# Second-layer FFN: up and gate products moved from single F32 matmuls to three-term F32R matmuls on split high and low operands, with the rotated weights and the transposed activations split as they leave PSUM

A Trainium2 kernel in raw Bass, reviewed for correctness before it was run.

## The reference

~~~python
import numpy as np
import jax
import jax.numpy as jnp
def _softmax(x, axis=-1):
    return jax.nn.softmax(x, axis=axis)
def _gelu(x):
    return jax.nn.gelu(x, approximate=True)
def _silu(x):
    return jax.nn.silu(x)
def _sigmoid(x):
    return jax.nn.sigmoid(x)
def _layernorm(x, axis=-1, eps=1e-05):
    m = jnp.mean(x, axis=axis, keepdims=True)
    v = jnp.var(x, axis=axis, keepdims=True)
    return (x - m) / jnp.sqrt(v + eps)
def _scatter_add(tgt, idx, src, axis=0):
    return tgt.at[idx].add(src)
def _segment_sum(src, seg, n):
    return jax.ops.segment_sum(src, seg, n)
kernel_name = 'mk_seq_preln_d2_jaxref_r8_9b059a'
def setup_inputs(seed: int=0):
    np.random.seed(seed)
    _w = jnp.asarray
    def _L0_attn_setup():
        import jax, jax.numpy as jnp
        import numpy as np
        B, S, D = (2, 256, 256)
        H = 16
        HD = D // H
        key = jax.random.key(seed)
        k1, k2, k3, k4, k5 = jax.random.split(key, 5)
        x = jax.random.normal(k1, (B, S, D), dtype=jnp.bfloat16)
        W_qkv = (jax.random.normal(k2, (D, 3 * D), dtype=jnp.float32) * (1.0 / np.sqrt(D))).astype(jnp.bfloat16)
        b_qkv = (jax.random.normal(k3, (3 * D,), dtype=jnp.float32) * 0.02).astype(jnp.bfloat16)
        W_out = (jax.random.normal(k4, (D, D), dtype=jnp.float32) * (1.0 / np.sqrt(D))).astype(jnp.bfloat16)
        b_out = (jax.random.normal(k5, (D,), dtype=jnp.float32) * 0.02).astype(jnp.bfloat16)
        return {'x': x, 'W_qkv': W_qkv, 'b_qkv': b_qkv, 'W_out': W_out, 'b_out': b_out}
    _L0_attn_in = _L0_attn_setup()
    def _L0_ffn_setup():
        import jax, jax.numpy as jnp
        import numpy as np
        TOP_K = 2
        key = jax.random.key(seed)
        k1, k2, k3, k4, k5 = jax.random.split(key, 5)
        B, S, H, O, E = (2, 128, 256, 256, 8)
        hidden_states = jax.random.normal(k1, (B, S, H), dtype=jnp.float32)
        router_w = jax.random.normal(k2, (O * E, H), dtype=jnp.float32) * 0.02
        router_b = jnp.zeros((O * E,), dtype=jnp.float32)
        expert_w = jax.random.normal(k3, (E, O, H), dtype=jnp.float32) * 0.02
        expert_b = jnp.zeros((E, O), dtype=jnp.float32)
        return {'hidden_states': hidden_states, 'router_w': router_w, 'router_b': router_b, 'expert_w': expert_w, 'expert_b': expert_b}
    _L0_ffn_in = _L0_ffn_setup()
    def _L1_attn_setup():
        import jax, jax.numpy as jnp
        import numpy as np
        import math
        B, S, H, Dh, Dr, HID, C = (2, 256, 16, 128, 64, 256, 64)
        def _linear(x, w, b):
            return x @ w.T + b
        def _rope(x):
            d = x.shape[-1]
            s = x.shape[2]
            inv_freq = 1.0 / 10000.0 ** (jnp.arange(0, d, 2, dtype=jnp.float32) / d)
            sinusoid = jnp.arange(s, dtype=jnp.float32)[:, None] * inv_freq[None, :]
            sin, cos = (jnp.sin(sinusoid), jnp.cos(sinusoid))
            x1 = x[..., 0::2]
            x2 = x[..., 1::2]
            rot = jnp.stack([x1 * cos - x2 * sin, x1 * sin + x2 * cos], axis=-1)
            return rot.reshape(x.shape)
        key = jax.random.key(seed)
        ks = jax.random.split(key, 9)
        sc = 0.02
        return {'x': jax.random.normal(ks[0], (B, S, HID), jnp.float32), 'd_kv_w': jax.random.normal(ks[1], (C, HID), jnp.float32) * sc, 'd_kv_b': jnp.zeros((C,), jnp.float32), 'u_k_w': jax.random.normal(ks[2], (H * Dh, C), jnp.float32) * sc, 'u_k_b': jnp.zeros((H * Dh,), jnp.float32), 'u_v_w': jax.random.normal(ks[3], (H * Dh, C), jnp.float32) * sc, 'u_v_b': jnp.zeros((H * Dh,), jnp.float32), 'd_q_w': jax.random.normal(ks[4], (C, HID), jnp.float32) * sc, 'd_q_b': jnp.zeros((C,), jnp.float32), 'u_q_w': jax.random.normal(ks[5], (H * Dh, C), jnp.float32) * sc, 'u_q_b': jnp.zeros((H * Dh,), jnp.float32), 'qr_w': jax.random.normal(ks[6], (H * Dr, C), jnp.float32) * sc, 'qr_b': jnp.zeros((H * Dr,), jnp.float32), 'out_w': jax.random.normal(ks[7], (HID, H * Dh), jnp.float32) * sc, 'out_b': jnp.zeros((HID,), jnp.float32)}
    _L1_attn_in = _L1_attn_setup()
    def _L1_ffn_setup():
        import jax, jax.numpy as jnp
        import numpy as np
        HIDDEN = 256
        INTER = 1024
        SCALE = 64.0
        def fwht(x):
            orig_shape = x.shape
            n = orig_shape[-1]
            x = x.reshape(-1, n)
            h = 1
            while h < n:
                x = x.reshape(-1, n // (2 * h), 2, h)
                a, b = (x[:, :, 0, :], x[:, :, 1, :])
                x = jnp.stack([a + b, a - b], axis=2).reshape(-1, n)
                h *= 2
            return (x / jnp.sqrt(jnp.asarray(n, x.dtype))).reshape(orig_shape)
        key = jax.random.key(seed)
        ks = jax.random.split(key, 8)
        inp = jax.random.normal(ks[0], (4, 256, HIDDEN), dtype=jnp.float32)
        SU_ug = jnp.where(jax.random.bernoulli(ks[1], 0.5, (HIDDEN,)), 1.0, -1.0).astype(jnp.float32)
        SU_dp = jnp.where(jax.random.bernoulli(ks[2], 0.5, (INTER,)), 1.0, -1.0).astype(jnp.float32)
        Wscale_ug = jax.random.uniform(ks[3], (2 * INTER,), jnp.float32, 0.5, 1.5)
        Wscale_dp = jax.random.uniform(ks[4], (HIDDEN,), jnp.float32, 0.5, 1.5)
        W_up = jax.random.normal(ks[5], (INTER, HIDDEN), dtype=jnp.float32) * 0.02
        W_gate = jax.random.normal(ks[6], (INTER, HIDDEN), dtype=jnp.float32) * 0.02
        W_down = jax.random.normal(ks[7], (HIDDEN, INTER), dtype=jnp.float32) * 0.02
        return {'input': inp, 'SU_ug': SU_ug, 'SU_dp': SU_dp, 'Wscale_ug': Wscale_ug, 'Wscale_dp': Wscale_dp, 'W_up': W_up, 'W_gate': W_gate, 'W_down': W_down}
    _L1_ffn_in = _L1_ffn_setup()
    _d = {'L0_attn_x': _L0_attn_in['x'], 'L0_attn_W_qkv': _L0_attn_in['W_qkv'], 'L0_attn_b_qkv': _L0_attn_in['b_qkv'], 'L0_attn_W_out': _L0_attn_in['W_out'], 'L0_attn_b_out': _L0_attn_in['b_out'], 'L0_ffn_router_w': _L0_ffn_in['router_w'], 'L0_ffn_router_b': _L0_ffn_in['router_b'], 'L0_ffn_expert_w': _L0_ffn_in['expert_w'], 'L0_ffn_expert_b': _L0_ffn_in['expert_b'], 'L1_attn_d_kv_w': _L1_attn_in['d_kv_w'], 'L1_attn_d_kv_b': _L1_attn_in['d_kv_b'], 'L1_attn_u_k_w': _L1_attn_in['u_k_w'], 'L1_attn_u_k_b': _L1_attn_in['u_k_b'], 'L1_attn_u_v_w': _L1_attn_in['u_v_w'], 'L1_attn_u_v_b': _L1_attn_in['u_v_b'], 'L1_attn_d_q_w': _L1_attn_in['d_q_w'], 'L1_attn_d_q_b': _L1_attn_in['d_q_b'], 'L1_attn_u_q_w': _L1_attn_in['u_q_w'], 'L1_attn_u_q_b': _L1_attn_in['u_q_b'], 'L1_attn_qr_w': _L1_attn_in['qr_w'], 'L1_attn_qr_b': _L1_attn_in['qr_b'], 'L1_attn_out_w': _L1_attn_in['out_w'], 'L1_attn_out_b': _L1_attn_in['out_b'], 'L1_ffn_SU_ug': _L1_ffn_in['SU_ug'], 'L1_ffn_SU_dp': _L1_ffn_in['SU_dp'], 'L1_ffn_Wscale_ug': _L1_ffn_in['Wscale_ug'], 'L1_ffn_Wscale_dp': _L1_ffn_in['Wscale_dp'], 'L1_ffn_W_up': _L1_ffn_in['W_up'], 'L1_ffn_W_gate': _L1_ffn_in['W_gate'], 'L1_ffn_W_down': _L1_ffn_in['W_down']}
    _x0 = _d['L0_attn_x']
    _d['L0_attn_x'] = jax.random.normal(jax.random.fold_in(jax.random.key(seed), 1), (1, 2048, 256), dtype=_x0.dtype)
    del _x0
    return _d
def reference(L0_attn_x, L0_attn_W_qkv, L0_attn_b_qkv, L0_attn_W_out, L0_attn_b_out, L0_ffn_router_w, L0_ffn_router_b, L0_ffn_expert_w, L0_ffn_expert_b, L1_attn_d_kv_w, L1_attn_d_kv_b, L1_attn_u_k_w, L1_attn_u_k_b, L1_attn_u_v_w, L1_attn_u_v_b, L1_attn_d_q_w, L1_attn_d_q_b, L1_attn_u_q_w, L1_attn_u_q_b, L1_attn_qr_w, L1_attn_qr_b, L1_attn_out_w, L1_attn_out_b, L1_ffn_SU_ug, L1_ffn_SU_dp, L1_ffn_Wscale_ug, L1_ffn_Wscale_dp, L1_ffn_W_up, L1_ffn_W_gate, L1_ffn_W_down):
    def _L0_attn_ref(x, W_qkv, b_qkv, W_out, b_out):
        import jax, jax.numpy as jnp
        import numpy as np
        B, S, D = (2, 256, 256)
        H = 16
        HD = D // H
        n_batch, n_tokens, _ = x.shape
        qkv = x @ W_qkv + b_qkv
        q, k, v = jnp.split(qkv, 3, axis=-1)
        q_h = q.reshape(n_batch, n_tokens, H, HD).transpose(0, 2, 1, 3)
        k_h = k.reshape(n_batch, n_tokens, H, HD).transpose(0, 2, 1, 3)
        v_h = v.reshape(n_batch, n_tokens, H, HD).transpose(0, 2, 1, 3)
        scale = jnp.asarray(np.sqrt(HD), dtype=x.dtype)
        coef = jnp.einsum('bhqd,bhkd->bhqk', q_h, k_h) / scale
        causal = jnp.tril(jnp.ones((n_tokens, n_tokens), dtype=bool))
        coef = jnp.where(causal[None, None], coef, jnp.asarray(-jnp.inf, dtype=coef.dtype))
        attn = jax.nn.softmax(coef, axis=-1)
        att_h = jnp.einsum('bhqk,bhkd->bhqd', attn, v_h)
        att = att_h.transpose(0, 2, 1, 3).reshape(n_batch, n_tokens, D)
        return att @ W_out + b_out
    def _L0_ffn_ref(hidden_states, router_w, router_b, expert_w, expert_b):
        import jax, jax.numpy as jnp
        import numpy as np
        TOP_K = 2
        B, S, H = hidden_states.shape
        E, O, _ = expert_w.shape
        T = B * S
        h = hidden_states.reshape(T, H)
        logits = (h @ router_w.T + router_b).reshape(T, O, E)
        probs = jax.nn.softmax(logits.astype(jnp.float32), axis=-1)
        w, sel = jax.lax.top_k(probs, TOP_K)
        w = w / jnp.sum(w, axis=-1, keepdims=True)
        w = w.astype(h.dtype)
        t_idx = jnp.arange(T)[:, None, None]
        c = jnp.zeros((T, E), dtype=h.dtype).at[t_idx, sel].add(w)
        expert_out = jnp.einsum('th,eoh->teo', h, expert_w) + expert_b[None, :, :]
        final = jnp.einsum('te,teo->to', c, expert_out)
        return final.reshape(B, S, O)
    def _L1_attn_ref(x, d_kv_w, d_kv_b, u_k_w, u_k_b, u_v_w, u_v_b, d_q_w, d_q_b, u_q_w, u_q_b, qr_w, qr_b, out_w, out_b):
        import jax, jax.numpy as jnp
        import numpy as np
        import math
        B, S, H, Dh, Dr, HID, C = (2, 256, 16, 128, 64, 256, 64)
        def _linear(x, w, b):
            return x @ w.T + b
        def _rope(x):
            d = x.shape[-1]
            s = x.shape[2]
            inv_freq = 1.0 / 10000.0 ** (jnp.arange(0, d, 2, dtype=jnp.float32) / d)
            sinusoid = jnp.arange(s, dtype=jnp.float32)[:, None] * inv_freq[None, :]
            sin, cos = (jnp.sin(sinusoid), jnp.cos(sinusoid))
            x1 = x[..., 0::2]
            x2 = x[..., 1::2]
            rot = jnp.stack([x1 * cos - x2 * sin, x1 * sin + x2 * cos], axis=-1)
            return rot.reshape(x.shape)
        b, s, _ = x.shape
        kv_c = _linear(x, d_kv_w, d_kv_b)
        k_c = _linear(kv_c, u_k_w, u_k_b).reshape(b, s, H, Dh)
        k_r = _linear(kv_c, qr_w, qr_b).reshape(b, s, H, Dr)
        v = _linear(kv_c, u_v_w, u_v_b).reshape(b, s, H, Dh)
        q_c_lat = _linear(x, d_q_w, d_q_b)
        q_c = _linear(q_c_lat, u_q_w, u_q_b).reshape(b, s, H, Dh)
        q_r = _linear(q_c_lat, qr_w, qr_b).reshape(b, s, H, Dr)
        q_r = _rope(q_r.transpose(0, 2, 1, 3)).transpose(0, 2, 1, 3)
        k_r = _rope(k_r.transpose(0, 2, 1, 3)).transpose(0, 2, 1, 3)
        q = jnp.concatenate([q_c, q_r], axis=-1)
        k = jnp.concatenate([k_c, k_r], axis=-1)
        scale = 1.0 / math.sqrt(Dh + Dr)
        scores = jnp.einsum('bqhd,bkhd->bhqk', q, k) * scale
        probs = jax.nn.softmax(scores, axis=-1)
        ctx = jnp.einsum('bhqk,bkhd->bqhd', probs, v).reshape(b, s, H * Dh)
        return _linear(ctx, out_w, out_b)
    def _L1_ffn_ref(input, SU_ug, SU_dp, Wscale_ug, Wscale_dp, W_up, W_gate, W_down):
        import jax, jax.numpy as jnp
        import numpy as np
        HIDDEN = 256
        INTER = 1024
        SCALE = 64.0
        def fwht(x):
            orig_shape = x.shape
            n = orig_shape[-1]
            x = x.reshape(-1, n)
            h = 1
            while h < n:
                x = x.reshape(-1, n // (2 * h), 2, h)
                a, b = (x[:, :, 0, :], x[:, :, 1, :])
                x = jnp.stack([a + b, a - b], axis=2).reshape(-1, n)
                h *= 2
            return (x / jnp.sqrt(jnp.asarray(n, x.dtype))).reshape(orig_shape)
        n = SU_ug.shape[0]
        x = input.reshape(-1, n)
        x = fwht(x * SU_ug) / SCALE
        x_up = x @ W_up.T * (Wscale_ug[:INTER] * SCALE)
        x_gate = x @ W_gate.T * (Wscale_ug[INTER:] * SCALE)
        x = jax.nn.silu(x_gate) * x_up
        x = fwht(x * SU_dp) / SCALE
        x = x @ W_down.T * (Wscale_dp * SCALE)
        return x.reshape(input.shape)
    x = L0_attn_x
    x = x + _L0_attn_ref(_layernorm(x, axis=-1), L0_attn_W_qkv, L0_attn_b_qkv, L0_attn_W_out, L0_attn_b_out)
    x = x + _L0_ffn_ref(_layernorm(x, axis=-1), L0_ffn_router_w, L0_ffn_router_b, L0_ffn_expert_w, L0_ffn_expert_b)
    x = x + _L1_attn_ref(_layernorm(x, axis=-1), L1_attn_d_kv_w, L1_attn_d_kv_b, L1_attn_u_k_w, L1_attn_u_k_b, L1_attn_u_v_w, L1_attn_u_v_b, L1_attn_d_q_w, L1_attn_d_q_b, L1_attn_u_q_w, L1_attn_u_q_b, L1_attn_qr_w, L1_attn_qr_b, L1_attn_out_w, L1_attn_out_b)
    x = x + _L1_ffn_ref(_layernorm(x, axis=-1), L1_ffn_SU_ug, L1_ffn_SU_dp, L1_ffn_Wscale_ug, L1_ffn_Wscale_dp, L1_ffn_W_up, L1_ffn_W_gate, L1_ffn_W_down)
    return x
_drawn_inputs = setup_inputs
def setup_inputs(seed=0):
    import zlib
    import numpy as np
    out = dict(_drawn_inputs(seed))
    spreads = {'L0_ffn_router_b': (0.0, 0.1),
     'L0_ffn_expert_b': (0.0, 0.1),
     'L1_attn_d_kv_b': (0.0, 0.1),
     'L1_attn_u_k_b': (0.0, 0.1),
     'L1_attn_u_v_b': (0.0, 0.1),
     'L1_attn_d_q_b': (0.0, 0.1),
     'L1_attn_u_q_b': (0.0, 0.1),
     'L1_attn_qr_b': (0.0, 0.1),
     'L1_attn_out_b': (0.0, 0.1)}
    factors = {}
    for name, (base, spread) in spreads.items():
        noise = np.random.default_rng([zlib.crc32(name.encode()), seed]).standard_normal(out[name].shape)
        drawn = base * np.exp(spread * noise) if base else spread * noise
        out[name] = jnp.asarray(drawn.astype(out[name].dtype))
    for name, factor in factors.items():
        out[name] = (out[name] * factor).astype(out[name].dtype)
    return out
~~~

## The kernel before

This version passed the check below.

Parts that the change does not touch are left out, as marked.

~~~python
from contextlib import ExitStack
import concourse.bass as bass
from concourse import mybir
F32 = mybir.dt.float32
BF16 = mybir.dt.bfloat16
F32R = mybir.dt.float32r
ACT = mybir.ActivationFunctionType
ALU = mybir.AluOpType
AX_X = mybir.AxisListType.X
P = 128
BANK = 512
EPS = 1e-5
MASKED = -1e30
class Signal:
    def __init__(self, sem):
        self.sem, self.n, self.trip, self.per = sem, 0, None, 0
    def by(self, ins, step=1):
        ins.then_inc(self.sem, step)
        self.n += step
        return self.n
    def lift(self, eng):
        eng.sem_inc(self.sem, 1)
# ... lines 23 to 31 left out
def decoder_two_layers(nc, x_in, wq0, bq0, wk0, bk0, wv, bv, wout, bout, rwT, ewT, eb3, c_pick,
# ... lines 33 to 35 left out
    T, D = x_in.shape[1], x_in.shape[2]
    NT, KD, NB = T // P, D // P, T // BANK
    NH = 16
    HD = 16
    E, O = 8, D
    C = 64
    DH = 128
    INTER = wupT.shape[1]
    NI = INTER // P
    pe, dve, act, pool, sp = nc.tensor, nc.vector, nc.scalar, nc.gpsimd, nc.sync
    top = ExitStack()
    def sb(ctx, name, shape, dt=F32):
        return ctx.enter_context(nc.sbuf_tensor(name, shape, dt))
    def signal(name):
        return Signal(top.enter_context(nc.semaphore(name)))
    with top:
        psS = top.enter_context(nc.psum_tensor("psS", [P, 4 * BANK], F32))
        psT = [top.enter_context(nc.psum_tensor(f"psT{i}", [P, BANK], F32)) for i in range(2)]
        psO = top.enter_context(nc.psum_tensor("psO", [P, BANK], F32))
        psP = top.enter_context(nc.psum_tensor("psP", [P, BANK], F32))
# ... lines 56 to 94 left out
        def layernorm(x, h):
# ... lines 96 to 106 left out
            for t in range(NT):
                s_h.by(dve.tensor_scalar(h[:, t, :], x[:, t, :], mv[:, t, 0:1], rstd[:, t:t + 1],
                                         ALU.subtract, ALU.mult))
        def to_features(h, hT, idn, dt):
            per = 4 if dt == F32 else 8
            first = s_h.n - NT
            jobs = [(t, k) for k in range(KD) for t in range(NT)]
            freed = [(s_ev, s_ev.n), (s_eva, s_eva.n)]
            for g in range(len(jobs) // per):
                bank = psT[g % 2][:, :] if dt == F32 else psTb[g % 2]
                freed[g % 2][0].wait(pe, freed[g % 2][1])
                for n, (t, k) in enumerate(jobs[g * per:(g + 1) * per]):
                    s_h.wait(pe, first + t + 1)
                    ins = pe.transpose(bank[:, n * P:(n + 1) * P], h[:, t, k * P:(k + 1) * P], idn)
                s_mm.by(ins)
                t0, k0 = jobs[g * per]
                dst = hT[:, k0, t0 * P:(t0 + per) * P]
                if g % 2:
                    s_mm.wait(act)
                    freed[1] = (s_eva, s_eva.by(act.copy(dst, bank[:, 0:per * P])))
                else:
                    s_mm.wait(dve)
                    freed[0] = (s_ev, s_ev.by(dve.tensor_copy(dst, bank[:, 0:per * P])))
            s_eva.wait(pe)
            s_ev.wait(pe)
        first_layer = ExitStack()
        pmax = sb(top, "pmax", [P, 4])
# ... lines 134 to 137 left out
        EO = E * O
# ... lines 139 to 142 left out
        with ExitStack() as L:
# ... lines 144 to 147 left out
            PAIRS, W = NH // 2, HD + 1
# ... lines 149 to 174 left out
            N = ExitStack()
# ... lines 176 to 211 left out
            for t in range(NT):
                bank = (psO, psP)[t % 2]
                s_ev.wait(pe, freed[t % 2])
                for k in range(KD):
                    ins = pe.matmul(bank[:, 0:D], hAT[:, k, t * P:(t + 1) * P], wv_s[:, k, :],
                                    start=(k == 0), stop=(k == KD - 1))
                s_mm.by(ins)
                s_mm.wait(dve)
                freed[t % 2] = s_ev.by(dve.tensor_tensor(vtok[:, t, :, 0:HD], bank[:, 0:D].rearrange("p (h d) -> p h d", d=HD),
                                                         bv_s[:, :].rearrange("p (h d) -> p h d", d=HD), ALU.add))
            s_ev.wait(pe)
            s_ev.wait(pool)
            s_wp = signal("s_wp")
            s_vp = signal("s_vp")
# ... lines 226 to 256 left out
            def project(c, what, par):
# ... lines 258 to 269 left out
                else:
                    for h, rows in enumerate(half):
                        s_qk0.by(act.activation(qA[rows, c % 2, h, :], psP[rows, :], ACT.Identity, bias=b_p[rows, 0:1],
                                                scale=HD ** -0.5))
            def maxima(c, par, after, par_after):
                ready = s_qk0.n
                n = 0
                for r in range(4):
                    for h in range(2):
                        for j in range(c + 1):
                            w = BANK if j < c else (r + 1) * P
                            x = tok["bankA"]
                            bank = psT[x]
                            tok["bankA"] = 1 - x
                            s_ma.wait(pe, tok["freeA"][x])
# ... lines 285 to 308 left out
            def finish_shift():
                c, tok["unfinished"] = tok["unfinished"], None
                cols = slice(c * BANK, (c + 1) * BANK)
                s_nx.wait(pe)
                s_qk0.wait(pe)
# ... lines 314 to 319 left out
                s_qk0.wait(dve, tok["q_at"][c])
                s_qc.by(dve.tensor_copy(qB[:, :, cols], qA[:, c % 2, :, :]))
                s_ns.wait(pool)
                s_qc.wait(pool)
                for h, rows in enumerate((slice(32, 64), slice(96, P))):
                    own_steps()
                    s_sh.by(pool.tensor_tensor(qB[rows, h, cols].rearrange("p (r q) -> p r q", r=4),
                                               nmT[rows, None, :].broadcast_to([32, 4, P]), blocks[rows, :, :], ALU.mult))
                tok["shift"][c] = s_sh.n
            def exponentials0(par, c, h, u):
# ... lines 330 to 356 left out
            def weighted(pair, par, c, h, u, done):
# ... lines 358 to 373 left out
                s_no.wait(act)
                s_ob.by(act.copy(sums[:, h, 4 * c:4 * c + 4, :], psO[:, 0:4 * W].rearrange("p (r w) -> p r w", w=W)))
                if c == 3:
                    s_ob.wait(dve)
                    link(dve.reciprocal(rs[:, h, :], sums[:, h, :, HD]))
                    s_no.by(dve.tensor_tensor(ctx0[:, :, bass.ds((pair * 2 + h) * HD, HD)], sums[:, h, :, 0:HD],
                                              rs[:, h, :, None].broadcast_to([P, NT, HD]), ALU.mult))
            tok = {"bankA": 0, "freeA": [s_ma.n - 1, s_ma.n], "bankB": 0, "unfinished": None,
                   "used": [s_sb.n] * 4, "shift": [0] * 4, "pb": [s_pb.n - 1, s_pb.n], "q_at": [s_qk0.n] * 4}
# ... lines 383 to 397 left out
            PT = sb(L, "PT0", [P, 2, 4 * 3 * BANK + 10 * P], BF16)
# ... lines 399 to 405 left out
            with nc.Fori(0, PAIRS // 2) as two:
# ... lines 407 to 410 left out
                for par in range(2):
# ... lines 412 to 423 left out
                    for c in range(4):
                        for h in range(2):
                            for q, _ in enumerate(exponentials0(par, c, h, u)):
                                if job >= 3:
                                    next(steps, None)
# ... lines 429 to 445 left out
            for k in range(KD):
                for g in range(NT // 8):
                    s_ev.wait(pe)
                    for m in range(8):
                        ins = pe.transpose(psTb[0][:, m * P:(m + 1) * P], ctx0[:, g * 8 + m, k * P:(k + 1) * P], identb[:, :])
                    s_mm.by(ins)
                    s_mm.wait(dve)
                    s_ev.by(dve.tensor_copy(ctx0T[:, k, g * 8 * P:(g + 1) * 8 * P], psTb[0]))
            s_ev.wait(pe)
            freed = [s_ev.n] * 2
            for t in range(NT):
                bank = (psO, psP)[t % 2]
                s_ev.wait(pe, freed[t % 2])
                for k in range(KD):
                    ins = pe.matmul(bank[:, 0:D], ctx0T[:, k, t * P:(t + 1) * P], wout_s[:, k, :],
                                    start=(k == 0), stop=(k == KD - 1))
                s_mm.by(ins)
                s_mm.wait(dve)
                link(dve.tensor_tensor(x2[:, t, :], bank[:, 0:D], bout_s[:, :], ALU.add))
                freed[t % 2] = s_ev.by(dve.tensor_tensor(x1[:, t, :], x2[:, t, :], x1[:, t, :], ALU.add))
            s_ev.wait(dve)
            nc.all_engine_barrier()
        with ExitStack() as L:
# ... lines 469 to 485 left out
            layernorm(x1, hB)
            to_features(hB, hBT, identb[:, :], BF16)
            def products(bank, t, parts, q, cols):
                for s in range(3):
                    for k in range(KD):
                        pe.matmul(bank, hBT[:, k, t * P:(t + 1) * P], parts[s][:, k, cols],
                                  start=(s == 0 and k == 0), stop=False)
                return pe.matmul(bank, pick[:, q, :], b3[:, cols], start=False, stop=True)
            def logits(t):
                s_lc.wait(pe)
                for j in range(4):
                    s_lg.by(products(psS[:, j * BANK:(j + 1) * BANK], t, rw3, 0, slice(j * BANK, (j + 1) * BANK)))
            def take_logits(t):
# ... lines 499 to 501 left out
                for j in range(4):
                    s_lg.wait(act, 4 * t + j + 1)
                    s_lc.by(act.copy(Lg[:, t % 2, 2 * j:2 * j + 2, :],
                                     psS[:, j * BANK:(j + 1) * BANK].rearrange("p (e o) -> p e o", o=O)))
            def experts(t):
                s_mix.wait(pe)
                s_xs.wait(pe)
                for j, bank in enumerate((psT[0], psT[1], psO, psP)):
                    s_ex.by(products(bank[:, :], t, ew3, 1, slice(j * BANK, (j + 1) * BANK)))
            def best_pairs(t):
# ... lines 512 to 517 left out
            def best_two(t):
# ... lines 519 to 526 left out
                s_sig.wait(dve)
                s_gap.by(dve.tensor_tensor(gap[:, :], best, second, ALU.subtract))
                s_gap.wait(act)
                act.activation(w12[:, b, 0, :], gap[:, :], ACT.Tanh, scale=0.5)
                s_sig.by(act.activation(w12[:, b, 1, :], gap[:, :], ACT.Sigmoid, scale=-1.0))
                s_gap.wait(pool)
                s_e2.wait(pool)
# ... lines 534 to 536 left out
                for m in range(2):
                    s_e2.wait(pool)
                    s_e2.by(pool.tensor_tensor(sel[:, b, :, m, :], Lg[:, b, :, :],
                                               two[:, b, m:m + 1, :].broadcast_to([P, E, O]), ALU.subtract))
            def weigh(t):
                b = t % 2
                s_sig.wait(dve)
                s_e2.wait(dve)
                for m in range(2):
                    ins = dve.scalar_tensor_tensor(out=sel[:, b, :, m, :], in0=sel[:, b, :, m, :], scalar=0.0,
                                                   in1=w12[:, b, m:m + 1, :].broadcast_to([P, E, O]), op0=ALU.is_ge, op1=ALU.mult)
                s_mu.by(ins)
                s_mu.wait(act)
                s_mix.wait(act)
                for e in range(E):
                    weights = sel[:, b, e, :, :].rearrange("p s o -> p (s o)")
                    s_cs.by(act.activation(weights, weights, ACT.Copy, accum_out=csum[:, b, e:e + 1]))
            def combine(t):
                b = t % 2
                s_cs.wait(dve)
                for e in range(E // 2):
                    s_ex.wait(dve, 4 * t + e // 2 + 1)
                    prev = x1[:, t, :] if e == 0 else x2[:, t, :]
                    ins = dve.scalar_tensor_tensor(out=x2[:, t, :], in0=psT[e // 2][:, (e % 2) * O:(e % 2 + 1) * O],
                                                   scalar=csum[:, b, e:e + 1], in1=prev, op0=ALU.mult, op1=ALU.add)
                    if e < E // 2 - 1:
                        link(ins)
                s_mp.wait(act)
                s_cs.wait(act)
                for e in range(E // 2, E):
                    bank = (psO, psP)[e // 2 - 2]
                    s_ex.wait(act, 4 * t + e // 2 + 1)
                    s_xs.by(act.activation(scaled[:, e - E // 2, :], bank[:, (e % 2) * O:(e % 2 + 1) * O], ACT.Copy,
                                           scale=csum[:, b, e:e + 1]))
                s_mix.by(ins)
                s_mix.wait(pool)
# ... lines 573 to 597 left out
        with ExitStack() as L:
            SLOTS = NH + 1
            SCALE = float(DH + C) ** -0.5
# ... lines 601 to 604 left out
            BT = sb(L, "BT", [P, SLOTS, D])
# ... lines 606 to 612 left out
            with ExitStack() as N:
# ... lines 614 to 627 left out
                load(s_load3, bq_s[:, :], bq)
                for r, src in enumerate((qr1T, qr2T)):
                    for half in (rotary, latent):
                        load(s_load3, qr_s[r][half, :, :], src)
                for r, src in enumerate((br1, br2)):
                    for half in (rotary, latent):
                        load(s_load3, br[r][half, 0:NH], src)
# ... lines 635 to 646 left out
                s_load2.wait(dve)
                to_features(hC, hCT, ident[:, :], F32)
                for j in range(NB):
                    for k in range(KD):
                        ins = pe.matmul(psS[:, j * BANK:(j + 1) * BANK], dlat_s[:, k, :], hCT[:, k, j * BANK:(j + 1) * BANK],
                                        start=(k == 0), stop=(k == KD - 1))
                s_mm.by(ins)
                s_mm.wait(dve)
                link(dve.tensor_scalar(latf, psS[:, :], blat_s[:, 0:1], None, ALU.add))
                link(dve.tensor_copy(lat_hi[:, :], latf))
                link(dve.tensor_tensor(lat_lo[:, :], latf, lat_hi[:, :].bitcast(F32), ALU.subtract))
                s_dve.wait(pe)
                for g in range(NT // 4):
                    s_ev.wait(pe)
                    for m in range(4):
                        ins = pe.transpose(psT[0][:, m * P:(m + 1) * P], latf[:, (4 * g + m) * P:(4 * g + m + 1) * P], ident[:, :])
                    s_mm.by(ins)
                    s_mm.wait(dve)
                    kv = psT[0][:, :].rearrange("p (m c) -> p m c", c=P)[:, :, C:2 * C]
                    link(dve.tensor_copy(kv_both[:, 4 * g:4 * g + 4, 0:C], kv))
                    s_ev.by(dve.tensor_tensor(kv_both[:, 4 * g:4 * g + 4, C:2 * C], kv,
                                              kv_both[:, 4 * g:4 * g + 4, 0:C].bitcast(F32), ALU.subtract))
                for h in range(NH):
                    bank, eng, copy, sig = ((psO, dve, dve.tensor_copy, s_ev), (psT[1], act, act.copy, s_eva))[h % 2]
                    sig.wait(pe)
                    s_mm.by(pe.matmul(bank[0:C, 0:D], uv_s[:, h, :], outw_s[:, h, :], start=True, stop=True))
                    s_mm.wait(eng)
                    copy(BT[0:C, h + 1, :], bank[0:C, 0:D])
                    sig.by(copy(BT[C:2 * C, h + 1, :], bank[0:C, 0:D]))
                link(dve.memset(BT[:, 0, :], 0.0))
                for h in range(NH):
                    ins = pe.matmul(psP[:, 0:D], buv_s[:, h:h + 1].broadcast_to([P, P]), outw_s[:, h, :],
                                    start=(h == 0), stop=(h == NH - 1))
                s_mm.by(ins)
                s_mm.wait(dve)
                link(dve.tensor_tensor(outb_s[:, :], psP[:, 0:D], outb_s[:, :], ALU.add))
                for t in range(NT):
# ... lines 684 to 687 left out
                for r in range(2):
                    dve.tensor_scalar(qr_s[r][rotary, :, :], qr_s[r][rotary, :, :], SCALE, None, ALU.mult)
                    link(dve.tensor_scalar(br[r][rotary, 0:NH], br[r][rotary, 0:NH], SCALE, None, ALU.mult))
                    link(dve.tensor_copy(qr_hi[r][:, 0:NH, :], qr_s[r][:, :, :]))
                    link(dve.tensor_tensor(qr_lo[r][:, 0:NH, :], qr_s[r][:, :, :], qr_hi[r][:, 0:NH, :].bitcast(F32), ALU.subtract))
                s_eva.wait(pe)
                s_ev.wait(pe)
                for g in range(2):
                    bank = psT[g]
                    for m in range(8):
                        ins = pe.matmul(bank[0:C, m * C:(m + 1) * C], uq_s[:, 8 * g + m, :], uk_s[:, 8 * g + m, :],
                                        start=True, stop=True)
                    s_mm.by(ins)
                    s_mm.wait(dve)
                    heads = slice(8 * g, 8 * g + 8)
                    src = bank[0:C, :].rearrange("p (h c) -> p h c", c=C)
                    link(dve.tensor_copy(fold_hi[:, heads, :], src))
                    link(dve.tensor_tensor(fold_lo[:, heads, :], src, fold_hi[:, heads, :].bitcast(F32), ALU.subtract))
                s_dve.wait(pe)
                for h in range(NH):
                    ins = pe.matmul(psP[0:C, h:h + 1], uk_s[:, h, :], bq_s[:, h:h + 1], start=True, stop=True)
                s_mm.by(ins)
                s_mm.wait(dve)
                link(dve.memset(beta[:, :], 0.0))
                link(dve.tensor_copy(beta[latent, 0:NH], psP[0:C, 0:NH]))
                link(dve.tensor_scalar(beta[latent, 0:NH], beta[latent, 0:NH], SCALE, None, ALU.mult))
                for row in (beta, *br):
                    dve.tensor_copy(row[:, NH:SLOTS], row[:, 0:1])
# ... lines 716 to 732 left out
            cT = sb(L, "cT", [P, P])
            part = sb(L, "part", [P, D])
            s_wt = signal("s_wt")
            s_pj = signal("s_pj")
# ... lines 737 to 747 left out
            for w in (*wr_hi, *wr_lo):
                link(dve.tensor_scalar(w[:, :], ident[:, :], 0.0, None, ALU.mult))
            s_dve.wait(pool)
            for sig, eng in ((s_wt, pool), (s_qk, pool), (s_pj, pe), (s_op, pe), (s_pd, dve), (s_m0, dve), (s_hi, act),
# ... lines 752 to 770 left out
            def project(piece, slot, b):
                j, kind = divmod(piece, 3)
                cols = slice(j * BANK, (j + 1) * BANK)
                s_aa.wait(pe)
                s_pa.wait(pe)
                s_pd.wait(pe)
                s_wt.wait(pe)
                if kind < 2:
                    pe.matmul(psP[:, :], wr_lo[kind][:, :], lat_hi[:, cols], start=True, stop=False)
                    pe.matmul(psP[:, :], wr_hi[kind][:, :], lat_lo[:, cols], start=False, stop=False)
                    s_pj.by(pe.matmul(psP[:, :], wr_hi[kind][:, :], lat_hi[:, cols], start=False, stop=True))
                else:
                    pe.matmul(psP[:, :], fl[:, :, :].rearrange("p a n -> p (a n)"), lat_hi[0:C, cols], start=True, stop=False)
                    pe.matmul(psP[:, :], fh[:, :, :].rearrange("p a n -> p (a n)"), lat_lo[0:C, cols], start=False, stop=False)
                    s_pj.by(pe.matmul(psP[:, :], fh[:, :, :].rearrange("p a n -> p (a n)"), lat_hi[0:C, cols], start=False, stop=True))
            def read_piece(piece, slot, b):
                j, kind = divmod(piece, 3)
                cols = slice(j * BANK, (j + 1) * BANK)
                eng = dve if kind < 2 else act
                s_pj.wait(eng)
                s_qk.wait(eng, tok["read"][eng])
                if kind < 2:
                    s_pd.by(dve.scalar_tensor_tensor(out=rot[kind][:, :], in0=psP[:, :], scalar=br[kind][:, slot],
                                                     in1=trig[:, kind, cols], op0=ALU.add, op1=ALU.mult))
                else:
                    s_wt.wait(act)
                    act.activation(whole[latent, :], psP[latent, :], ACT.Identity, bias=beta_h[latent, 0:1], scale=SCALE)
                    s_sc.wait(act)
                    s_pa.by(act.activation(qk_hi[b][latent, 0, cols], psP[latent, :], ACT.Identity, bias=beta_h[latent, 0:1],
                                           scale=SCALE))
                if kind == 0:
                    return
# ... lines 803 to 807 left out
                if kind == 1:
                    for m, rows in enumerate((rotary, latent)):
                        hi, lo = qk_hi[b][rotary, m, cols], qk_lo[b][rotary, m, cols]
                        for dst in (hi, whole[rotary, :]):
                            s_qk.wait(pool)
                            s_qk.by(pool.tensor_tensor(dst, rot[0][rows, :], rot[1][rows, :], ALU.add))
                        s_qk.wait(pool)
                        s_qk.by(pool.tensor_tensor(lo, whole[rotary, :], hi.bitcast(F32), ALU.subtract))
                else:
                    s_qk.by(pool.tensor_tensor(qk_lo[b][latent, 0, cols], whole[latent, :],
                                               qk_hi[b][latent, 0, cols].bitcast(F32), ALU.subtract))
                tok["read"][eng] = s_qk.n
            tok = {"read": {dve: s_qk.n, act: s_qk.n}}
# ... lines 821 to 837 left out
            def exponentials(n, half):
                p = n % 2
                if half == 0:
                    s_nm.wait(act)
                    s_tr.wait(act, tok["tr"])
                    s_rd.wait(act, tok["rd"])
                cols = slice(half * 2 * BANK, (half + 1) * 2 * BANK)
                tok["exp"][half] = s_exp.by(act.activation(prob[:, p, cols], psS[:, cols], ACT.Exp, bias=nmax[:, p:p + 1],
                                                           scale=1.0, accum_out=den[:, p, half:half + 1]))
            def turn(n, g):
                bank = psT[g % 2][:, :]
                s_exp.wait(pe, tok["exp_now"][g // 2])
                s_lo.wait(pe, tok["lo"][g % 2])
                for m in range(4):
                    ins = pe.transpose(bank[:, m * P:(m + 1) * P], prob[:, n % 2, (4 * g + m) * P:(4 * g + m + 1) * P],
                                       ident[:, :])
                tok["turned"][g] = s_tr.by(ins)
            def high(g):
                s_tr.wait(act, tok["turned"][g])
                s_pv.wait(act, tok["pv"][g])
                tok["hi"][g] = s_hi.by(act.copy(probT[:, 4 * g:4 * g + 4, 0:P],
                                                psT[g % 2][:, :].rearrange("p (m q) -> p m q", q=P)))
            def low(g):
                s_hi.wait(dve, tok["hi"][g])
                src = psT[g % 2][:, :].rearrange("p (m q) -> p m q", q=P)
                tok["lo"][g % 2] = tok["low"][g] = s_lo.by(
                    dve.tensor_tensor(probT[:, 4 * g:4 * g + 4, P:2 * P], src,
                                      probT[:, 4 * g:4 * g + 4, 0:P].bitcast(F32), ALU.subtract))
            def context(g):
                s_lo.wait(pe, tok["low"][g])
# ... lines 868 to 881 left out
            def output(n, slot):
# ... lines 883 to 889 left out
                s_ac.wait(act)
                s_aa.by(act.activation(part[:, :], psP[:, 0:D], ACT.Copy, scale=rden[:, p:p + 1]))
                s_aa.wait(pool)
                s_qk.wait(pool)
                s_wt.wait(pool)
                s_ac.wait(pool)
                s_ac.by(pool.tensor_tensor(x2[:, i, :], x2[:, i, :], part[:, :], ALU.add))
            def step(n, this, before, nxt):
                i = n % NT
# ... lines 899 to 931 left out
                if i == 0:
                    take_weights(nxt)
            first = slice(0, 1)
            take_weights(first)
            for piece in range(12):
                project(piece, first, 0)
                read_piece(piece, first, 0)
            for bank in psT:
                s_ct.by(dve.memset(bank[:, :], 0.0))
            for part_of in range(2):
                s_lo.by(dve.tensor_scalar(probT[:, :, part_of * P:(part_of + 1) * P], ident[:, None, :].broadcast_to([P, NT, P]),
                                          0.0, None, ALU.mult))
            s_rd.by(dve.memset(rden[:, :], 0.0))
            s_lo.wait(dve)
            s_rd.wait(dve)
            s_ct.wait(dve)
            tok.update(exp=[s_exp.n] * 2, tr=s_tr.n, rd=s_rd.n, turned=[0] * 4, low=[s_lo.n] * 4, lo=[s_lo.n] * 2,
                       hi=[0, 0, s_hi.n - 1, s_hi.n], pv=[0] * 4)
            context(0)
            context(1)
            for j in range(NB):
                scores(0, j)
                if j % 2:
                    half_max(0, j // 2)
            row_max(0)
            exponentials(0, 0)
            exponentials(0, 1)
            signals = (s_sc, s_exp, s_nm, s_pv, s_dve, s_tr, s_wt, s_pj, s_pd, s_pa, s_qk, s_m0, s_hi, s_lo, s_rd, s_ct,
                       s_op, s_aa, s_ac)
            PER_TILE = {s_sc: NB, s_exp: 2, s_nm: 1, s_pv: 4, s_dve: 1, s_tr: 4, s_m0: 2, s_hi: 4, s_lo: 4, s_rd: 1, s_ct: 1,
                        s_op: 1, s_aa: 1, s_ac: 1}
            PER_HEAD = {s_wt: 11, s_pj: 3 * NB, s_pd: 2 * NB, s_pa: NB, s_qk: 7 * NB}
            with nc.Fori(0, NH // 2) as pair:
                for sig in signals:
                    sig.enter(pair, 2 * NT * PER_TILE[sig] if sig in PER_TILE else 2 * PER_HEAD[sig])
                for n in range(2 * NT):
                    slot = [bass.ds(pair * 2 + n // NT + more, 1) for more in range(2)]
                    step(n, before=slot[0], this=slot[1], nxt=slot[1])
                for sig in signals:
                    sig.leave(NH // 2)
            tok["hi"] = [0, 0, s_hi.n - 1, s_hi.n]
            low(2)
            low(3)
            context(2)
            context(3)
            take_context()
            output(2 * NT - 1, slice(NH, NH + 1))
            s_ac.wait(dve)
            nc.all_engine_barrier()
        with ExitStack() as L:
            hD = sb(L, "hD", [P, NT, D])
            hDT = sb(L, "hDT", [P, KD, T])
            had = sb(L, "had", [P, 2, P])
            wug = sb(L, "wug", [P, 2, KD, INTER])
            wdn = sb(L, "wdn", [P, NI, D])
            wugH = sb(L, "wugH", [P, 2, KD, INTER])
            wdnH = sb(L, "wdnH", [P, NI, D])
            su1 = sb(L, "su1", [P, KD])
            su2 = sb(L, "su2", [P, NI])
            wsc = sb(L, "wsc", [P, 2, NI])
            wsd = sb(L, "wsd", [P, D])
            y = sb(L, "y", [P, NI, BANK])
            sg = sb(L, "sg", [P, 2, BANK])
            ot = sb(L, "ot", [P, 2, D])
            s_load4 = signal("s_load4")
            s_had = signal("s_had")
            load(s_load4, had[:, :, :], c_had.rearrange("s p n -> p s n"))
            for u, w in enumerate((wupT, wgateT)):
                load(s_load4, wug[:, u, :, :], w.rearrange("(k p) n -> p k n", p=P))
            load(s_load4, wdn[:, :, :], wdownT.rearrange("(k p) n -> p k n", p=P))
            load(s_load4, su1[:, :], su_ug)
            load(s_load4, su2[:, :], su_dp)
            load(s_load4, wsc[:, :, :], ws_ug)
            load(s_load4, wsd[:, :], broadcast(ws_dp))
            layernorm(x2, hD)
            s_load4.wait(pe)
            s_load4.wait(dve)
            s_load4.wait(act)
            s_load4.wait(pool)
            link(dve.tensor_scalar(su1[:, :], su1[:, :], float(D) ** -0.5, None, ALU.mult))
            s_dve.wait(act)
            link(dve.tensor_scalar(wsd[:, :], wsd[:, :], float(INTER) ** -0.5, None, ALU.mult))
            def minus(a, b):
                return bin(a & b).count("1") % 2
            freed, n = [s_eva.n] * 4, 0
            for u in range(2):
                for k in range(KD):
                    for c in range(INTER // BANK):
                        bank = psS[:, (n % 4) * BANK:(n % 4 + 1) * BANK]
                        s_eva.wait(pe, freed[n % 4])
                        cols = slice(c * BANK, (c + 1) * BANK)
                        for g in range(KD):
                            ins = pe.matmul(bank, had[:, minus(k, g), :], wug[:, u, g, cols], start=(g == 0), stop=(g == KD - 1))
                        s_mm.by(ins)
                        s_mm.wait(act)
                        freed[n % 4] = s_eva.by(act.activation(wugH[:, u, k, cols], bank, ACT.Copy, scale=su1[:, k:k + 1]))
                        n += 1
            src, dst, h = wdn, wdnH, 1
            while h < NI:
                a, o = (w[:, :, :].rearrange("p (b two h) n -> p b two (h n)", two=2, h=h) for w in (src, dst))
                for side, op in enumerate((ALU.add, ALU.subtract)):
                    s_had.wait(pool)
                    s_had.by(pool.tensor_tensor(o[:, :, side, :], a[:, :, 0, :], a[:, :, 1, :], op))
                src, dst, h = dst, src, 2 * h
            to_features(hD, hDT, ident[:, :], F32)
            s_had.wait(pe)
            freed = [s_ev.n] * 2
            for i in range(NI):
                bank = (psO, psP)[i % 2]
                s_ev.wait(pe, freed[i % 2])
                s_mm.by(pe.matmul(bank[:, 0:D], had[:, 0, :], src[:, i, :], start=True, stop=True))
                s_mm.wait(dve)
                freed[i % 2] = s_ev.by(dve.scalar_tensor_tensor(out=dst[:, i, :], in0=bank[:, 0:D], scalar=su2[:, i:i + 1],
                                                                in1=wsd[:, :], op0=ALU.mult, op1=ALU.mult))
            wdnH = dst
            s_ev.wait(pe)
            for c in range(NB):
                toks = slice(c * BANK, (c + 1) * BANK)
                for m in range(NI):
                    b = m % 2
                    up, gate = psS[:, (2 * b) * BANK:(2 * b + 1) * BANK], psS[:, (2 * b + 1) * BANK:(2 * b + 2) * BANK]
                    s_lc.wait(pe, max(s_lc.n - 1, 0))
                    for u, bank in enumerate((up, gate)):
                        for k in range(KD):
                            ins = pe.matmul(bank, wugH[:, u, k, m * P:(m + 1) * P], hDT[:, k, toks],
                                            start=(k == 0), stop=(k == KD - 1))
                    s_lg.by(ins)
                    s_lg.wait(act)
                    s_lc.wait(act, max(s_lc.n - 1, 0))
                    s_sig.by(act.activation(sg[:, b, :], gate, ACT.Silu, scale=wsc[:, 1, m:m + 1]))
                    s_sig.wait(dve)
                    if m == 0:
                        s_ex.wait(dve)
                    s_lc.by(dve.scalar_tensor_tensor(out=y[:, m, :], in0=up, scalar=wsc[:, 0, m:m + 1], in1=sg[:, b, :],
                                                     op0=ALU.mult, op1=ALU.mult))
                s_lc.wait(pe)
                for q in range(BANK // P):
                    t = c * (BANK // P) + q
                    bank = (psO, psP)[t % 2]
                    s_mix.wait(pe, max(s_mix.n - 1, 0))
                    for m in range(NI):
                        ins = pe.matmul(bank[:, 0:D], y[:, m, q * P:(q + 1) * P], wdnH[:, m, :], start=(m == 0), stop=(m == NI - 1))
                    s_ex.by(ins)
                    s_ex.wait(dve)
                    if t >= 2:
                        s_store.wait(dve)
                    s_mix.by(dve.tensor_tensor(ot[:, t % 2, :], bank[:, 0:D], x2[:, t, :], ALU.add))
                    s_mix.wait(sp)
                    s_store.by(sp.dma_start(out[0, t * P:(t + 1) * P, :], ot[:, t % 2, :]), 16)
            s_store.wait(sp)
def kernel(**inputs):
    import numpy as np
    import concourse.bacc as bacc
    from concourse.bass_utils import run_bass_kernel_spmd as run
    a = {k: np.asarray(v) for k, v in inputs.items()}
    T, D = a["L0_attn_x"].shape[1:]
    NH, HD, C, DH, E = 16, 16, 64, 128, 8
    lay = {}
    lay["x"] = a["L0_attn_x"]
    W, b = a["L0_attn_W_qkv"], a["L0_attn_b_qkv"]
    pairs = list(range(NH // 2)) + [0]
    for name, w, b1 in (("q", W[:, 0:D], b[0:D]), ("k", W[:, D:2 * D], b[D:2 * D])):
        cols = np.zeros((D, NH // 2, 2, 64), w.dtype)
        cols[..., 0:HD] = w.reshape(D, NH // 2, 2, HD)
        rows = np.zeros((NH // 2, 2, 64), w.dtype)
        rows[..., 0:HD] = b1.reshape(NH // 2, 2, HD)
        if name == "k":
            rows[..., 32:36] = 1
        lay["w" + name] = cols.reshape(D, NH // 2, P)[:, pairs]
        lay["b" + name + "0"] = rows.reshape(NH // 2, P)[pairs].T
    lay["wv"], lay["bv"] = W[:, 2 * D:], b[2 * D:]
# ... lines 1103 to 1130 left out
    lay["wdownT"] = a["L1_ffn_W_down"].T
    lay["ident"] = np.eye(P, dtype=np.float32)
    lay["mask"] = np.triu(np.full((P, P), MASKED, np.float32), 1)
    blocks = np.zeros((2, 64, 4, P), W.dtype)
# ... lines 1135 to 1146 left out
    for name, v in lay.items():
        v = np.ascontiguousarray(v)
        arrays[f"in_{name}"] = v
        args.append(nc.dram_tensor(f"in_{name}", v.shape, mybir.dt.from_np(v.dtype), kind="ExternalInput").ap())
    out = nc.dram_tensor("out_x", (1, T, D), F32, kind="ExternalOutput").ap()
# ... lines 1152 to 1155 left out
~~~

## The change

The up and gate products of the last FFN are to run as F32R matmuls while keeping close to full fp32 accuracy. Each operand is stored as a rounded high part and a residual low part. ScalarE writes the high part from PSUM and VectorE subtracts it from the same PSUM bank to get the low part. Each output bank then accumulates low×high, high×low and high×high over both K tiles, and the tiny low×low term is dropped.

~~~diff
--- before.py
+++ after.py
@@ -979,13 +979,13 @@
             s_ac.wait(dve)
             nc.all_engine_barrier()
         with ExitStack() as L:
             hD = sb(L, "hD", [P, NT, D])
-            hDT = sb(L, "hDT", [P, KD, T])
+            hDT = [sb(L, f"hDT{q}", [P, KD, T], F32R) for q in range(2)]
             had = sb(L, "had", [P, 2, P])
             wug = sb(L, "wug", [P, 2, KD, INTER])
             wdn = sb(L, "wdn", [P, NI, D])
-            wugH = sb(L, "wugH", [P, 2, KD, INTER])
+            wugH = [sb(L, f"wugH{q}", [P, 2, KD, INTER], F32R) for q in range(2)]
             wdnH = sb(L, "wdnH", [P, NI, D])
             su1 = sb(L, "su1", [P, KD])
             su2 = sb(L, "su2", [P, NI])
             wsc = sb(L, "wsc", [P, 2, NI])
@@ -1012,29 +1012,46 @@
             s_dve.wait(act)
             link(dve.tensor_scalar(wsd[:, :], wsd[:, :], float(INTER) ** -0.5, None, ALU.mult))
             def minus(a, b):
                 return bin(a & b).count("1") % 2
-            freed, n = [s_eva.n] * 4, 0
+            freed, n = [s_ev.n] * 4, 0
             for u in range(2):
                 for k in range(KD):
                     for c in range(INTER // BANK):
                         bank = psS[:, (n % 4) * BANK:(n % 4 + 1) * BANK]
-                        s_eva.wait(pe, freed[n % 4])
+                        s_ev.wait(pe, freed[n % 4])
                         cols = slice(c * BANK, (c + 1) * BANK)
                         for g in range(KD):
                             ins = pe.matmul(bank, had[:, minus(k, g), :], wug[:, u, g, cols], start=(g == 0), stop=(g == KD - 1))
                         s_mm.by(ins)
                         s_mm.wait(act)
-                        freed[n % 4] = s_eva.by(act.activation(wugH[:, u, k, cols], bank, ACT.Copy, scale=su1[:, k:k + 1]))
+                        s_eva.by(act.activation(wugH[0][:, u, k, cols], bank, ACT.Copy, scale=su1[:, k:k + 1]))
+                        s_eva.wait(dve)
+                        freed[n % 4] = s_ev.by(dve.scalar_tensor_tensor(out=wugH[1][:, u, k, cols], in0=bank,
+                                                                        scalar=su1[:, k:k + 1],
+                                                                        in1=wugH[0][:, u, k, cols].bitcast(F32),
+                                                                        op0=ALU.mult, op1=ALU.subtract))
                         n += 1
             src, dst, h = wdn, wdnH, 1
             while h < NI:
                 a, o = (w[:, :, :].rearrange("p (b two h) n -> p b two (h n)", two=2, h=h) for w in (src, dst))
                 for side, op in enumerate((ALU.add, ALU.subtract)):
                     s_had.wait(pool)
                     s_had.by(pool.tensor_tensor(o[:, :, side, :], a[:, :, 0, :], a[:, :, 1, :], op))
                 src, dst, h = dst, src, 2 * h
-            to_features(hD, hDT, ident[:, :], F32)
+            first, freed = s_h.n - NT, [s_ev.n] * 2
+            for g in range(KD * NT // 4):
+                k, t0 = g // (NT // 4), 4 * (g % (NT // 4))
+                s_ev.wait(pe, freed[g % 2])
+                for m in range(4):
+                    s_h.wait(pe, first + t0 + m + 1)
+                    ins = pe.transpose(psT[g % 2][:, m * P:(m + 1) * P], hD[:, t0 + m, k * P:(k + 1) * P], ident[:, :])
+                s_mm.by(ins)
+                s_mm.wait(act)
+                hi, lo = (part[:, k, t0 * P:(t0 + 4) * P] for part in hDT)
+                s_eva.by(act.copy(hi, psT[g % 2][:, :]))
+                s_eva.wait(dve)
+                freed[g % 2] = s_ev.by(dve.tensor_tensor(lo, psT[g % 2][:, :], hi.bitcast(F32), ALU.subtract))
             s_had.wait(pe)
             freed = [s_ev.n] * 2
             for i in range(NI):
                 bank = (psO, psP)[i % 2]
@@ -1051,11 +1068,11 @@
                     b = m % 2
                     up, gate = psS[:, (2 * b) * BANK:(2 * b + 1) * BANK], psS[:, (2 * b + 1) * BANK:(2 * b + 2) * BANK]
                     s_lc.wait(pe, max(s_lc.n - 1, 0))
                     for u, bank in enumerate((up, gate)):
-                        for k in range(KD):
-                            ins = pe.matmul(bank, wugH[:, u, k, m * P:(m + 1) * P], hDT[:, k, toks],
-                                            start=(k == 0), stop=(k == KD - 1))
+                        for n, (k, wp, hp) in enumerate((k, wp, hp) for k in range(KD) for wp, hp in ((1, 0), (0, 1), (0, 0))):
+                            ins = pe.matmul(bank, wugH[wp][:, u, k, m * P:(m + 1) * P], hDT[hp][:, k, toks],
+                                            start=(n == 0), stop=(n == 3 * KD - 1))
                     s_lg.by(ins)
                     s_lg.wait(act)
                     s_lc.wait(act, max(s_lc.n - 1, 0))
                     s_sig.by(act.activation(sg[:, b, :], gate, ACT.Silu, scale=wsc[:, 1, m:m + 1]))
~~~

## The check

The check is the build for the chip, then a run in the instruction-level simulator with its race detector on. The run must end, and the outputs must be finite and agree with the reference within bounds. The ways it can end:

A. it passes
B. a data race: two accesses to the same memory (SBUF, PSUM or DRAM) that nothing orders, a PSUM bank conflict among them
C. a semaphore race: a wait that different increments can meet, or an increment or clear that is not ordered with a wait and can change what the wait sees
D. deadlock or hang: instructions wait on each other for ever, whether the build finds the cycle, the simulator stops, or the run times out
E. NaN or inf turns up in an output or on the way
F. wrong values: finite, but they differ from the reference by more than the check allows
G. a read of memory that was never written or still holds another tile's data, or an access out of bounds
H. the build refuses the kernel: no space, an operand or instruction that the hardware rules do not allow, or a check of the builder such as low-precision accumulation
I. the chip stops the program with an error

## The review, before the run

**SBUF space.** `hDT` and `wugH` each grow from 16 to 32 KiB per partition. The last block then holds 16+32+1+16+8+32+8+1+16+4+2, about 136 KiB, plus a few small tables. `x2` and the identities come on top, against about 208 KiB usable. The attention block with its `qk`, `prob`, `probT` and `lat` buffers looks larger, so space is safe. The buffers now cover other remains of the attention block, but `nc.all_engine_barrier()` stands before any of them is written.

**psS in the weight rotation.** Eight rounds go over four banks.
- PE writes a bank and ACT waits `s_mm.wait(act)`. ACT writes `wugH[0]` and signals `s_eva`.
- DVE waits `s_eva.wait(dve)`, reads the same bank and `wugH[0]`, and signals `s_ev`.
- PE reuses a bank after `s_ev.wait(pe, freed[n % 4])`, which is DVE's read four rounds earlier. That read came after ACT's, so one wait covers both readers.
- ACT and DVE never read one bank together. ACT may be on bank n+1 while DVE is on bank n.
- The initial `[s_ev.n] * 4` is a value already reached. Older users of psS lie behind the barrier.

**psT in the transposes.** There are `KD * NT // 4` = 8 groups over two banks with the same PE→ACT→DVE→PE chain. The first two waits use the current `s_ev.n`, so PE has also seen all eight low-part writes of `wugH[1]`, and through DVE's waits the ACT writes of `wugH[0]`. The attention block's `high`, `low` and `turn` already depend on this transitive order.

**hDT before the main loop.** PE no longer waits on `s_eva` directly. The remaining `s_ev.wait(pe)` after the down-weight loop covers the last low write, and DVE waited for ACT's high write before it. This is the dropped wait most worth suspecting, and it closes.

**su1 on DVE.** VectorE now reads `su1` as a scalar operand. It is scaled inside `link(...)`, which other code relies on to order dependent DVE instructions, as with `lat_hi` and `lat_lo`. `s_load4.wait(dve)` covers its load.

**Counts and deadlock.** Per round there is one `s_mm`, one `s_eva` and one `s_ev`, each raised by a single engine and outside any `Fori`. DVE finishes `layernorm` before the rotation and needs nothing from later PE work. PE waits only on older rounds. No cycle exists.

**Indices.** With g in 0..7, k = g//4 and t0 = 4·(g%4), so all 2×2048 columns of both `hDT` parts are written. The `s_h` target `first + t0 + m + 1` matches token tile t0+m. `wugH` is filled over u, k and both 512-column halves.

**Accumulation.** Each bank gets 2×3 matmuls, with `start=(n == 0)` and `stop=(n == 3 * KD - 1)`, that is n = 5. Up and gate use separate banks. The Trainium skill's PSUM page says a `first_mm` clears the written bits of the whole bank in the quadrants it writes. Only one group is open per bank, so this does no harm. Reusing `n`, `first` and `part` as Python names is harmless.

**Dtypes.** Both operands of each new matmul are F32R, and every writer of these tiles writes them as F32R. Residual inputs are read through `.bitcast(F32)`. The copy and subtract pair on `probT` and the F32R matmuls on `lat_hi` are precedents with the same 128×512 shape. The instruction without a visible precedent is `scalar_tensor_tensor` with an F32R output and `op1=ALU.subtract`. It deserves the least trust. Its order, (in0·scalar) − in1, is the one needed, and it has one PSUM input, as the VectorE rule demands.

**Numerics.** `su1` is ±1 times 256^-0.5, so ±1/16. ACT and DVE therefore scale exactly and the residual is that of the same product. The omitted term is low×low, second order in the F32R rounding. All values stay finite.

Chances: A 0.91, B 0.02, C 0.01, D 0.01, E 0.005, F 0.015, G 0.005, H 0.02, I 0.005.

Forecast: A

## The result

The version passed the check.

## Which parts matter

Each of these was run through the same check:

- the change without its part at lines 1021 to 1021 (from `s_eva.wait(pe, freed[n % 4])`) of the kernel before: deadlocked ("DeadlockException: Deadlock detected! / simulate(): machine quiescent with 63 timeline(s) still parked — deadlock: /   core 0 I-14450: parked on DeviceAcquire { device: Engine { engine: PE, component: WAIT_STAGE }, role: OTHER, parts: DeviceParts { mask: 65535, mode: 0 } }")

## Why

The change moves the release of the psS banks in the weight rotation, and of `psT[1]` in the transposes, from ScalarE's signal to VectorE's; `psT[0]` was already released by VectorE. That handover carries the most risk.

**psS in the weight rotation.** PE fills a bank and raises `s_mm`. ACT writes `wugH[0]` and raises `s_eva`. After `s_eva.wait(dve)`, VectorE reads the same bank and `wugH[0]`, and raises `s_ev`. PE reuses the bank after `s_ev.wait(pe, freed[n % 4])`. VectorE's read follows ACT's, so this single count covers both readers, and the two never read one bank together. Releasing on `s_eva` with an `s_eva` count would have let PE overwrite a bank VectorE was still reading; that form was not run.

**Semaphore and target must match.** The run with line 1021 in its old form kept `s_eva.wait(pe, freed[n % 4])` while `freed` held `s_ev` counts, and it deadlocked. In code order, PE's wait stands before the round's matmuls, and those stand before the `act.activation` that raises `s_eva`. PE is the waiter. The increment it needs belongs to ACT, which sits at `s_mm.wait(act)` for matmuls behind PE's own wait.

The shown code makes `s_ev` the larger count. The `vtok` loop adds 16, the `ctx0T` loop 4, the `wout_s` loop 16 and the `kv_both` loop 4, with nothing matching on `s_eva`. Lines left out may add to either. Both signals rise once per round, so a target ahead of `s_eva` by any amount already stops the first round. The message names PE's wait stage but no semaphore, so this reading comes from the code.

**psT in the transposes.** The eight groups use the same chain over two banks. `first, freed = s_h.n - NT, [s_ev.n] * 2` is taken after the rotation, so PE's first wait also covers every write of `wugH[1]`. Through VectorE's waits on ACT it covers `wugH[0]` as well.

**hDT before the main loop.** The old `to_features` ended with PE waits on both `s_eva` and `s_ev`. The new loop ends with neither. The down-weight loop starts from `freed = [s_ev.n] * 2`, so its first wait covers the last low part, and the high part came before that. `s_ev.wait(pe)` follows the loop.

**su1 as a scalar for VectorE.** VectorE now reads a column it scaled itself. The VectorE page of the Trainium skill says such a read can be stale with no semaphore between. Here `s_dve.wait(act)` stands before the activations, and `s_eva.wait(dve)` before VectorE's read, so the order runs through ACT. This takes `link` to raise `s_dve`; its body is left out.

**Accumulation.** Six matmuls form each sum. `start=(n == 0)` and `stop=(n == 3 * KD - 1)` mark the first and the sixth. Had `start` stayed at `k == 0`, the three terms of the first K tile would each have restarted the sum and two would have been lost (not run).

**Numerics.** The low part of the weights is (bank × scale) − high. If the layout, which is left out, passes the reference's ±1 signs as `su_ug`, the scale is ±1/16, a power of two, and the product is exact. Only low×low is dropped. The check accepted the result; the margin is not shown.

**Not settled.** Only one part was left out and run. Whether each other wait is needed, and how much accuracy the split saves, was not measured.

## On a chip

The pass leaves open whether the chip rounds the F32R writes of ScalarE and VectorE, and takes them into the matmul, as the simulator does; nothing shown settles that. The PSUM page of the skill says that two engines on one bank and quadrant at once raise an error on silicon, and the waits in the code keep ScalarE, VectorE and PE apart there.

## The review in hindsight

The forecast was right. The step that decided it was the bank handover: "That read came after ACT's, so one wait covers both readers." It applied the same order to `psT`, and it picked out the direct `s_eva` wait that PE no longer has before the main loop, then closed it with the remaining `s_ev.wait(pe)`.

Two points could have been firmer. The review called the initial `[s_ev.n] * 4` "a value already reached", which holds only because the wait beside it also moved to `s_ev`. It did not say that the two edits must go together, and the run with line 1021 in its old form shows that the target could not move without the wait.

For `su1` it leaned on `link`, whose body is left out. The chain through `s_dve.wait(act)` and `s_eva.wait(dve)` gives the order with less taken on trust.

The instruction it trusted least, `scalar_tensor_tensor` with an F32R output, was accepted by the build.

## What to carry to other kernels

When the release of a buffer moves from one semaphore to another, check that the wait, the saved target and the increment all name the same semaphore; a target from one counter waited for on another may be met too early, or never if the increments still missing lie behind the wait. When a second reader, on another engine, is added to one bank and quadrant of PSUM, release the bank on the last reader, and make that reader wait for the first. Where a direct wait disappears, find the chain of remaining waits that still covers the dropped producer.
